# A change to a kernel

A Trainium2 kernel in raw Bass. Each change is traced through the code before it is run; then its result is given, and at the end why.

## The inputs

From the reference program:

~~~python
kernel_name = 'mk_flamingo_gated_d2_seqx_r8_b1e6e2'
~~~

The reference program's inputs, by name, type and shape:

~~~text
x: float32 [4, 256, 256]
ctx_512: float32 [4, 256, 64]
g_xattn: float32 [2]
g_ffn: float32 [2]
L0_xattn_Wq: float32 [64, 64]
L0_xattn_Wk: float32 [64, 64]
L0_xattn_gamma_raw: float32 []
L0_ffn_Wr: float32 [16, 256]
L0_ffn_br: float32 [16]
L0_ffn_W1: float32 [1024, 256]
L0_ffn_W2: float32 [256, 1024]
L1_xattn_Wq: float32 [2048, 256]
L1_xattn_w_kc_q: float32 [16, 128, 192]
L1_xattn_w_kc_kv: float32 [16, 128, 64]
L1_xattn_W_qr: float32 [16, 192, 64]
L1_xattn_W_kr: float32 [16, 64, 64]
L1_xattn_Wo: float32 [256, 2048]
L1_ffn_router_w: float32 [32, 256]
L1_ffn_e_bias: float32 [32]
L1_ffn_W_gate: float32 [32, 256, 128]
L1_ffn_W_up: float32 [32, 256, 128]
L1_ffn_W_down: float32 [32, 128, 256]
L1_ffn_shared_gate: float32 [256, 256]
L1_ffn_shared_up: float32 [256, 256]
L1_ffn_shared_down: float32 [256, 256]
~~~

## The kernel

This version passes the check below. Parts that the changes do not touch are left out, as marked.

~~~python
from contextlib import ExitStack
import concourse.bass as bass
import numpy as np
from concourse import mybir
F32 = mybir.dt.float32
F16 = mybir.dt.float16
ALU = mybir.AluOpType
ACT = mybir.ActivationFunctionType
AX = mybir.AxisListType
P = 128
B, S, D = 4, 256, 256
T = B * S
NT = T // P
# ... lines 14 to 21 left out
H, HK, DQ, R = 16, 128, 192, 64
HALF = DQ // 2
PAIRS = H // 2
# ... lines 25 to 36 left out
class Norm:
    def __init__(self, sem, name, size):
        self.size = size
        self.stats, self.aggr, self.var = sem(name + "_stats"), sem(name + "_aggr"), sem(name + "_var")
        self.std, self.rstd, self.xn = sem(name + "_std"), sem(name + "_rstd"), sem(name + "_xn")
def norm_stats(dve, g, nm, q):
# ... lines 43 to 49 left out
    dve.tensor_scalar(g.var[:, n * q:n * q + n], g.mv[:, n * q:n * q + n, 1], LN_EPS, None,
                      ALU.add).then_inc(nm.var, 1)
# ... lines 52 to 55 left out
def norm_inverse(dve, g, nm, q):
    n = nm.size
    dve.wait_ge(nm.std, q + 1)
    dve.reciprocal(g.rstd[:, n * q:n * q + n], g.std[:, n * q:n * q + n]).then_inc(nm.rstd, 1)
def norm_apply(eng, g, nm, q):
    n = nm.size
    eng.wait_ge(nm.rstd, q + 1)
    for t in range(n * q, n * q + n):
        eng.tensor_scalar(g.XN[:, t, :], g.X[:, t, :], g.mv[:, t, 0:1], g.rstd[:, t:t + 1],
                          ALU.subtract, ALU.mult).then_inc(nm.xn, 1)
# ... lines 66 to 72 left out
FOLDS = 6
FOLD_SPLIT = (0, 1, 5)
UP = 64.0
UPW = 256.0
UPP = 256.0
# ... lines 78 to 143 left out
def stage_first_layer(nc, g, i):
    with ExitStack() as ctx:
        sb = lambda name, shape, dt=F32: ctx.enter_context(nc.sbuf_tensor(name, shape, dt))
        sem = lambda name: ctx.enter_context(nc.semaphore(name))
# ... lines 148 to 183 left out
        d_x, d_ctx, d_wqk, d_raw, d_rope = map(sem, ["d_x", "d_ctx", "d_wqk", "d_raw", "d_rope"])
        d_w1, d_w2, d_wr, d_br, d_sh = map(sem, ["d_w1", "d_w2", "d_wr", "d_br", "d_sh"])
        id_zero, id_ok, kv_mul, kv_sum, kv_ok, kvp_ok, lg_fill = map(
            sem, ["id_zero", "id_ok", "kv_mul", "kv_sum", "kv_ok", "kvp_ok", "lg_fill"])
        filled, hi_ok, emptied, at_ps = map(sem, ["filled", "hi_ok", "emptied", "at_ps"])
        tanh_ok, gam_ok, max_ok, rep_ok, a_ok, xa_ok = map(
            sem, ["tanh_ok", "gam_ok", "max_ok", "rep_ok", "a_ok", "xa_ok"])
        sim_ok, mix_ok, split_ok, fold_a, fold_b = map(sem, ["sim_ok", "mix_ok", "split_ok", "fold_a", "fold_b"])
        (xt_ps, xt_ok, lg_ps, lg_ok, top_ok, mark_ok, mk_ok, h_ps, gelu_ok, mask_ps, ms_ok, ht_ok, y_ps, x2_ok,
         x2t_ps, xh_ok, xl_ok) = map(
            sem, ["xt_ps", "xt_ok", "lg_ps", "lg_ok", "top_ok", "mark_ok", "mk_ok", "h_ps", "gelu_ok", "mask_ps",
                  "ms_ok", "ht_ok", "y_ps", "x2_ok", "x2t_ps", "xh_ok", "xl_ok"])
        n0, n1, n2 = Norm(sem, "n0", NT), Norm(sem, "n1", 2), Norm(sem, "n2", 2)
# ... lines 197 to 211 left out
        with nc.Block() as block:
            @block.sync
            def _(sp):
# ... lines 215 to 235 left out
                for r in range(2, 4):
                    sp.wait_ge(filled, N_FOLD + FOLDS * (r - 1))
                    load_pair(sp, g, i, r, r % 2)
            @block.gpsimd
            def _(pool):
# ... lines 241 to 253 left out
                pool.tensor_tensor(lt(kc), lt(CT), tab(ck, 0, DC), ALU.mult).then_inc(kv_mul, 1)
                pool.tensor_tensor(lt(ks)[:, :, :, 0:q], lt(CT)[:, :, :, q:DC], tab(sk, 0, q),
                                   ALU.mult).then_inc(kv_mul, 1)
                pool.tensor_tensor(lt(ks)[:, :, :, q:DC], lt(CT)[:, :, :, 0:q], tab(sk, q, DC),
                                   ALU.mult).then_inc(kv_mul, 1)
                pool.wait_ge(kv_mul, 3)
                pool.tensor_tensor(g.KV[:, :, 0, :], kc[:, :, :], ks[:, :, :], ALU.add).then_inc(kv_sum, 1)
# ... lines 261 to 264 left out
                for t in range(NT):
                    pool.tensor_scalar(XA[:, t, :], g.X[:, t, :], mix[:, 1, t:t + 1], mix[:, 2, t:t + 1],
                                       ALU.mult, ALU.add).then_inc(xa_ok, 1)
                def masked(b, n):
# ... lines 269 to 273 left out
                    pool.tensor_tensor(HT[b % 2][:, 2 * n:2 * n + 2, :], GL[u % 2][:, :, :], MS[u % 2][:, :, :],
                                       ALU.mult).then_inc(ht_ok, 1)
                pool.wait_ge(kvp_ok, 1)
                pool.tensor_tensor(g.KVP[:, 1, :, :], g.KV[:, :, 0, :], g.KVP[:, 0, :, :],
                                   ALU.subtract).then_inc(kvp_ok, 1)
                def fold_second(k):
                    r, f = k // FOLDS, k % FOLDS
                    if f in FOLD_SPLIT:
# ... lines 282 to 285 left out
                        pool.tensor_tensor(lo, FS[:, 0:w], hi, ALU.subtract).then_inc(fold_b, 1)
# ... lines 287 to 292 left out
            def _(pe):
# ... lines 294 to 374 left out
                def fold(k):
                    r, f = k // FOLDS, k % FOLDS
                    wait_empty(pe, N_FOLD + k - (2 if f >= 4 else 4))
                    if f == 0:
                        pe.wait_ge(g.d_w[r], DW)
                    fold_product(pe, g, r, f, fold_bank(k)).then_inc(filled, 1)
                def mask(b, n):
# ... lines 382 to 384 left out
                    for o in range(2):
                        for j in range(2):
                            for c in range(2):
                                block_no = 2 * (2 * n + o) + c
                                pick = MK[:, 2 * b + j, block_no:block_no + 1].broadcast_to([P, BLK])
                                mm = pe.matmul(g.ps[BLK * c:BLK * c + BLK, MB, S * o + j * P:S * o + (j + 1) * P],
# ... lines 391 to 408 left out
                for k in range(FOLDS):
                    if k == FOLDS // 2:
                        symmetric(0)
                    fold(k)
                for b in range(B):
# ... lines 414 to 416 left out
                    if b == 0:
                        for k in range(FOLDS, 2 * FOLDS):
                            fold(k)
                    norm_turn(pe, g, n1, b, g.ps[:, TB, :]).then_inc(xt_ps, 1)
                    pe.wait_ge(xt_ok, b + 1)
                    if b == 0:
                        wait_empty(pe, N_FOLD + 2 * FOLDS - 1)
# ... lines 424 to 429 left out
                    for n in range(UNITS):
# ... lines 431 to 433 left out
                        for o in range(2):
                            for k in range(KT):
                                mm = pe.matmul(g.ps[:, HB + u % 2, S * o:S * o + S],
# ... lines 437 to 454 left out
            def _(act):
# ... lines 456 to 458 left out
                def context(h):
                    act.activation(CTT[:, 512 * h:512 * h + 512], bank(N_CTX[h])[0:DC, :],
                                   ACT.Copy).then_inc(emptied, 1)
                def projection(h):
                    act.activation(V[:, 512 * h:512 * h + 512], bank(N_V[h])[0:DC, :], ACT.Copy,
                                   scale=1.0 / 16.0).then_inc(emptied, 1)
                def similarity(b):
                    o = bank(N_SIM[b])
                    act.activation(SIM[:, 2 * b:2 * b + 2, :], o, ACT.Copy).then_inc(sim_ok, 1)
                    act.activation(SIG[:, 2 * b:2 * b + 2, :], o, ACT.Sigmoid).then_inc(emptied, 1)
                context(0)
                act.activation(GT[:, :], bank(N_G)[0:DC, 0:DC], ACT.Copy).then_inc(emptied, 1)
# ... lines 471 to 480 left out
                for k in range(KT):
                    for h in range(2):
                        act.activation(W1T[:, k, 512 * h:512 * h + 512], bank(N_W1 + 2 * k + h),
                                       ACT.Copy).then_inc(emptied, 1)
                for q in range(4):
                    act.activation(W2T[:, 2 * q:2 * q + 2, :], bank(N_W2 + q), ACT.Copy).then_inc(emptied, 1)
                o = bank(N_WR)
                act.activation(WrT[:, :, :], o[:, 0:KT * NBLK], ACT.Copy)
                act.activation(g.rwT[:, :, :], o[:, S:S + KT * E], ACT.Copy).then_inc(emptied, 1)
                for h in range(2):
                    act.activation(g.KH[:, 512 * h:512 * h + 512], bank(N_KV + h), ACT.Copy,
                                   scale=-1.0).then_inc(hi_ok, 1)
                for n in range(3):
                    act.activation(g.shT[:, n, :, :], bank(N_SH + n), ACT.Copy,
                                   scale=UPW if n == 2 else 1.0).then_inc(emptied, 1)
                def fold(k):
                    r, f = k // FOLDS, k % FOLDS
                    act.wait_ge(filled, N_FOLD + k + 1)
                    o = fold_bank(k)
                    if f in FOLD_SPLIT:
                        w = 2 * DQ if f < 2 else D
                        fold_keep(act, g, r, r, f, o).then_inc(fold_a, 1)
                        split_no = len(FOLD_SPLIT) * r + FOLD_SPLIT.index(f)
                        if split_no >= 1:
                            act.wait_ge(fold_b, split_no)
                        act.activation(FS[:, 0:w], o[:, 0:w], ACT.Copy, scale=UP).then_inc(emptied, 1)
                    else:
                        fold_keep(act, g, r, r, f, o).then_inc(emptied, 1)
# ... lines 509 to 516 left out
                def mask(b, n):
                    u = UNITS * b + n
                    act.wait_ge(mask_ps, u + 1)
                    act.activation(MS[u % 2][:, :, :], g.ps[:, MB, :], ACT.Copy).then_inc(ms_ok, 1)
                def second_norm(b):
                    act.wait_ge(x2t_ps, b + 1)
                    act.activation(g.XH[:, :, S * b:S * b + S], g.ps[:, UB, :].rearrange("p (k s) -> p k s", k=KT),
                                   ACT.Copy).then_inc(xh_ok, 1)
                for k in range(FOLDS):
                    fold(k)
                for b in range(B):
                    norm_root(act, g, n1, b)
                    if b == 0:
                        for k in range(FOLDS, 2 * FOLDS):
                            fold(k)
                    act.wait_ge(xt_ps, b + 1)
                    act.activation(XT[b % 2][:, :, :], g.ps[:, TB, :], ACT.Copy).then_inc(xt_ok, 1)
# ... lines 534 to 544 left out
            def _(dve):
                def first(b):
                    dve.wait_ge(at_ps, b + 1)
                    dve.wait_ge(xa_ok, 2 * b + 2)
                    for j in range(2):
                        t = 2 * b + j
                        dve.scalar_tensor_tensor(out=g.X[:, t, :], in0=g.ps[:, AB, S * j:S * j + S],
                                                 scalar=gam[:, 3:4], in1=XA[:, t, :], op0=ALU.mult,
                                                 op1=ALU.add).then_inc(g.x_done, 1)
                    dve.wait_ge(g.x_done, 2 * b + 2)
                    norm_stats(dve, g, n1, b)
                def route(b):
# ... lines 557 to 561 left out
                    dve.tensor_tensor(LG[:, t, FILL:], g.ps[:, AB, 0:2 * NBLK].rearrange("p (t n) -> p t n", t=2),
                                      br[:, :].unsqueeze(1).broadcast_to([P, 2, NBLK]), ALU.add).then_inc(lg_ok, 1)
# ... lines 564 to 573 left out
                def second(b):
                    dve.wait_ge(y_ps, b + 1)
                    for j in range(2):
                        t = 2 * b + j
                        dve.scalar_tensor_tensor(out=g.X[:, t, :], in0=g.ps[:, YB, D * j:D * j + D],
                                                 scalar=g.gate[:, 2:3], in1=g.X[:, t, :], op0=ALU.mult,
                                                 op1=ALU.add).then_inc(x2_ok, 1)
                    dve.wait_ge(x2_ok, 2 * b + 2)
                    norm_stats(dve, g, n2, b)
                def rest(b):
                    dve.wait_ge(xh_ok, b + 1)
                    dve.tensor_tensor(g.XL[:, :, S * b:S * b + S], g.ps[:, UB, :].rearrange("p (k s) -> p k s", k=KT),
                                      g.XH[:, :, S * b:S * b + S], ALU.subtract).then_inc(xl_ok, 1)
                def kv_rest():
                    for h in range(2):
                        dve.wait_ge(hi_ok, h + 1)
                        dve.scalar_tensor_tensor(out=g.KL[:, 512 * h:512 * h + 512], in0=g.ps[:, (N_KV + h) % 4, :],
                                                 scalar=-1.0, in1=g.KH[:, 512 * h:512 * h + 512], op0=ALU.mult,
                                                 op1=ALU.subtract).then_inc(split_ok, 1)
                def mixture():
                    dve.wait_ge(tanh_ok, 2)
                    dve.tensor_scalar(gam[:, 1:2], gam[:, 0:1], -1.0, 1.0, ALU.mult, ALU.add).then_inc(gam_ok, 1)
                    dve.tensor_scalar(gam[:, 3:4], gam[:, 0:1], g.gate[:, 0:1], 0.5, ALU.mult,
                                      ALU.mult).then_inc(gam_ok, 1)
                    norm_inverse(dve, g, n0, 0)
                    dve.wait_ge(gam_ok, 2)
                    dve.tensor_scalar(gam[:, 2:3], gam[:, 1:2], g.gate[:, 0:1], None, ALU.mult).then_inc(gam_ok, 1)
                    dve.wait_ge(gam_ok, 3)
                    dve.wait_ge(n0.rstd, 1)
                    dve.tensor_scalar(mix[:, 0, :], g.rstd[:, :], gam[:, 2:3], None, ALU.mult).then_inc(mix_ok, 1)
                    dve.wait_ge(mix_ok, 1)
                    dve.tensor_scalar(mix[:, 1, :], mix[:, 0, :], 1.0, None, ALU.add).then_inc(mix_ok, 1)
                    dve.tensor_tensor(mix[:, 2, :], g.mv[:, :, 0], mix[:, 0, :], ALU.mult).then_inc(mix_ok, 1)
                    dve.wait_ge(mix_ok, 3)
                    dve.tensor_scalar(mix[:, 2, :], mix[:, 2, :], -1.0, None, ALU.mult).then_inc(mix_ok, 1)
                dve.wait_ge(d_x, 32)
                norm_stats(dve, g, n0, 0)
                for b in range(B):
# ... lines 612 to 642 left out
                    for j in range(2):
# ... lines 644 to 647 left out
                        dve.scalar_tensor_tensor(out=A[:, t, :], in0=SIM[:, t, :],
                                                 scalar=m8[:, j, ROUNDS - 1, last:last + 1],
                                                 in1=SIG[:, t, :], op0=ALU.is_ge, op1=ALU.mult).then_inc(a_ok, 1)
                first(B - 1)
                norm_inverse(dve, g, n1, B - 1)
                norm_apply(dve, g, n1, B - 1)
                rest(B - 3)
                second(B - 2)
                route(B - 1)
                norm_inverse(dve, g, n2, B - 2)
                norm_apply(dve, g, n2, B - 2)
                rest(B - 2)
                second(B - 1)
                norm_inverse(dve, g, n2, B - 1)
                norm_apply(dve, g, n2, B - 1)
                rest(B - 1)
def stage_latent_attention(nc, g, i):
    with ExitStack() as ctx:
        sb = lambda name, shape, dt=F32: ctx.enter_context(nc.sbuf_tensor(name, shape, dt))
        sem = lambda name: ctx.enter_context(nc.semaphore(name))
        two = lambda name, shape: [sb(f"{name}{u}", shape) for u in range(2)]
        two16 = lambda name, shape: [sb(f"{name}{u}", shape, F16) for u in range(2)]
        TM = two("TM", [HALF, 4, 512])
        RO = sb("RO", [HALF, 2, 2, 2, 512])
        Q = [two16(f"Q{h}", [P, T]) for h in range(2)]
        HI = [slice(0, DC), slice(DC, P)]
# ... lines 674 to 694 stand in the diff
        def pairs(eng, step, cross):
            for t in HEAD:
                step(0, 0, t, True, False)
            with eng.Fori(0, (PAIRS - 2) // 2, 1) as it:
                for u in range(2):
                    for t in TILES:
                        step(it * 2 + u, u, t, True, True)
                    for t in HEAD:
                        cross(it * 2 + (u + 1), 1 - u, t, True, True)
            for t in TILES:
                step(PAIRS - 2, 0, t, True, False)
            for t in HEAD:
                cross(PAIRS - 1, 1, t, False, False)
            for t in TILES:
                step(PAIRS - 1, 1, t, False, False)
        with nc.Block() as block:
            @block.sync
            def _(sp):
                with sp.Fori(0, PAIRS // 2 - 2, 1) as it:
                    for u in range(2):
                        r = it * 2 + (4 + u)
                        sp.wait_ge(fold_ps, it * 12 + (DONE + 6 * (u + 1)))
                        load_pair(sp, g, i, r, u)
            @block.tensor
            def _(pe):
                def fold(r, u, f):
                    pe.wait_ge(fold_ok, 6 * r + (f + FOLD0))
                    if f == 0:
                        pe.wait_ge(g.d_w[u], (r + (2 - u)) * (DW // 2))
                    fold_product(pe, g, u, f, g.ps[:, FO, :]).then_inc(fold_ps, 1)
                def queries(q, u, t):
                    n, h, a = t // 4, t // 2 % 2, t % 2
                    pe.wait_ge(rope_ok, 8 * q + (t - 1 + ROPE0))
                    pe.wait_ge(fold_ok, 6 * q + (2 + FOLD0))
# ... lines 729 to 731 left out
                                           cx[:, k, h * DQ + a * HALF:h * DQ + (a + 1) * HALF],
                                           xx[:, k, 512 * n:512 * n + 512], start=(k == 0 and m == 0),
                                           stop=(k == KT - 1 and m == 2))
                    mm.then_inc(q_ps, 1)
                def to_context(q, u, n):
                    pe.wait_ge(sum_ok, 8 * q + (4 * n + 4 + SUM0))
                    pe.wait_ge(fold_ok, 6 * q + (5 + FOLD0))
                    pe.wait_ge(qc_ok, 2 * q + (n + QC0))
                    for a in range(2):
                        for h in range(2):
                            mm = pe.matmul(g.ps[DC * h:DC * h + DC, QP, :], g.M[u][:, 2 * h + a, :],
                                           RO[:, n, h, a, :], start=(a == 0), stop=(a == 1))
                    mm.then_inc(qc_ps, 1)
                def scores(p, u, t):
                    pe.wait_ge(qc_ok, 2 * p + (t // 4 + 1 + QC0))
                    pe.wait_ge(exp_ok, 8 * p + (t - 1 + EXP0))
                    for h in range(2):
                        for m, kx in enumerate((g.KH, g.KL)):
                            mm = pe.matmul(g.ps[:, SC + t % 2, S * h:S * h + S], Q[h][u][:, t * P:(t + 1) * P],
                                           kx[:, S * (t // 2):S * (t // 2) + S], start=(m == 0), stop=(m == 1))
                    mm.then_inc(s_ps, 1)
# ... lines 753 to 758 stand in the diff
                            mm = pe.transpose(o[:, (4 * part + j) * P:(4 * part + j + 1) * P],
                                              PHL[t % 2][:, part, j // 2, (j % 2) * P:(j % 2 + 1) * P],
                                              g.ident16[:, :])
# ... lines 762 to 773 stand in the diff
                    output_share(pe, g, t // 2, range(0, 4) if t % 2 == 0 else range(4, PAIRS - 1))
                def step(p, u, t, asks, folds):
                    scores(p, u, t)
                    if asks:
                        queries(p + 1, 1 - u, t)
                    else:
                        shares(t)
                    if t == 1:
                        to_context(p, u, 1)
                    if t == AHEAD and asks:
                        to_context(p + 1, 1 - u, 0)
                    if folds and t >= 3:
                        fold(p + 2, u, t - 3)
                    if t in (3, 5, 7):
                        attend(p, t // 2 - 1)
                    if t >= 1:
                        turn(p, t - 1)
                def cross(p, u, t, asks, folds):
                    scores(p, u, t)
                    if asks:
                        queries(p + 1, 1 - u, t)
                    else:
                        if t == 0:
                            pe.wait_ge(rope_ok, 8 * PAIRS + ROPE0)
                            pe.wait_ge(cx_ok, 4 * p - 2 + CXOK0)
                        shares(t)
                    if t == 0:
                        if folds:
                            fold(p + 1, 1 - u, FOLDS - 1)
                        turn(p - 1, LAST)
                    else:
                        to_context(p, u, 1)
                        attend(p - 1, B - 1)
                        turn(p, 0)
                pe.wait_ge(credit, 1)
                for t in range(NT):
                    queries(0, 0, t)
                    if t == FIRST:
                        to_context(0, 0, 0)
                pairs(pe, step, cross)
                turn(PAIRS - 1, LAST)
                attend(PAIRS - 1, B - 1)
            @block.scalar
            def _(act):
                def fold(r, u, f):
                    act.wait_ge(fold_ps, 6 * r + (f + 1))
                    fold_keep(act, g, r, u, f, g.ps[:, FO, :]).then_inc(fold_hi if f in FOLD_SPLIT else fold_ok, 1)
                def to_context(q, u, n):
                    act.wait_ge(qc_ps, 2 * q + (n + 1 + QCPS0))
                    for h in range(2):
                        act.activation(Q[h][u][HI[h], 512 * n:512 * n + 512], g.ps[HI[h], QP, :],
# ... lines 825 to 841 stand in the diff
                    act.activation(g.XCH[:, bass.ds(p, 1), S * b:S * b + S], g.ps[:, CXB, 0:S],
                                   ACT.Copy, scale=1.0 / UPP).then_inc(cx_hi, 1)
                def step(p, u, t, asks, folds):
                    softmax(p, t)
                    if t == 1:
                        to_context(p, u, 1)
                    if t == AHEAD and asks:
                        to_context(p + 1, 1 - u, 0)
                    if folds and t >= 3:
# ... lines 851 to 856 stand in the diff
                    softmax(p, t)
# ... lines 858 to 867 stand in the diff
                pairs(act, step, cross)
                turned(PAIRS - 1, LAST)
                attended(PAIRS - 1, B - 1)
            @block.gpsimd
            def _(pool):
# ... lines 873 to 898 stand in the diff
                def rotate(q, t):
                    st, a = t // 2, t % 2
                    dve.wait_ge(q_ps, 8 * q + (t + 1))
                    dve.wait_ge(sum_ok, 8 * q + (2 * st - 2 + SUM0))
                    batches = lambda x: x.rearrange("p (b s) -> p b s", b=2)
                    over = lambda x: x.unsqueeze(1).broadcast_to([HALF, 2, S])
                    src = batches(g.ps[0:HALF, QA + a, :])
                    c, s = (0, 1) if a == 0 else (3, 2)
                    dve.tensor_tensor(batches(TM[st % 2][:, c, :]), src, over(g.cosq[:, a, :]), ALU.mult)
                    dve.tensor_tensor(batches(TM[st % 2][:, s, :]), src, over(g.sinq[:, 1 - a, :]),
                                      ALU.mult).then_inc(rope_ok, 1)
                def fold(r, u, f):
                    if f in FOLD_SPLIT:
                        dve.wait_ge(fold_hi, 3 * r + (FOLD_SPLIT.index(f) + 1))
                        fold_rest(dve, g, r, u, f, g.ps[:, FO, :]).then_inc(fold_ok, 1)
                def to_context(q, u, n):
                    cols = slice(512 * n, 512 * n + 512)
                    dve.wait_ge(qc_hi, 4 * q + (2 * n + 2))
                    for h in range(2):
                        m = dve.tensor_tensor(Q[h][u][HI[1 - h], cols], g.ps[HI[h], QP, :], Q[h][u][HI[h], cols],
                                              ALU.subtract)
                    m.then_inc(qc_ok, 1)
                def attended(p, b):
                    dve.wait_ge(cx_hi, 4 * p + (b + 1))
                    cols = slice(S * b, S * b + S)
                    dve.scalar_tensor_tensor(out=g.XCL[:, bass.ds(p, 1), cols], in0=g.ps[:, CXB, 0:S],
                                             scalar=1.0 / UPP, in1=g.XCH[:, bass.ds(p, 1), cols], op0=ALU.mult,
                                             op1=ALU.subtract).then_inc(cx_ok, 1)
                def lowest(p, t):
                    dve.wait_ge(s_ps, 8 * p + (t + 1))
                    dve.tensor_reduce(low[:, t % 2, :], g.ps[:, SC + t % 2, :].rearrange("p (h s) -> p h s", h=2),
# ... lines 930 to 974 stand in the diff
                for t in range(NT):
                    rotate(0, t)
# ... lines 977 to 984 stand in the diff
        sb = lambda name, shape, dt=F32: ctx.enter_context(nc.sbuf_tensor(name, shape, dt))
        sem = lambda name: ctx.enter_context(nc.semaphore(name))
        RING = 5
        GF, EF = 8 - TOP_G, 8 - TOP_E
        EP = ST_T * EPT
        eb = sb("eb", [P, E])
        EG = [sb(f"EG{n}", [P, EPT, KT, EI]) for n in range(RING)]
        EU = [sb(f"EU{n}", [P, EPT, KT, EI]) for n in range(RING)]
        ED = [sb(f"ED{n}", [P, EPT, D]) for n in range(RING)]
        XP = sb("XP", [P, 2, NT, D], F16)
        SG = sb("SG", [P, NT, E])
        SBI = sb("SBI", [P, NT, E])
        hl = sb("hl", [P, 2, NT * GROUPS, 2])
        tp = sb("tp", [P, 4, NT * GROUPS])
        GB = sb("GB", [P, NT, GF + GROUPS])
        GR = sb("GR", [P, NT, GF + GROUPS])
        g8 = sb("g8", [P, NT, 8])
        gm = sb("gm", [P, NT, GROUPS])
        mz = sb("mz", [P, NT, E])
        MB = sb("MB", [P, NT, EF + E])
# ... lines 1005 to 1007 left out
        MKb = sb("MKb", [P, NT, E], F16)
# ... lines 1009 to 1014 left out
        WP = sb("WP", [P, NT, 2, EP], F16)
# ... lines 1016 to 1018 left out
        tri = sb("tri", [P, P], F16)
        ones = sb("ones", [P, P], F16)
        own = sb("own", [P, EPT])
        SM = sb("SM", [P, NT, E * CAP], F16)
        STT = g.wide[:, :, :].rearrange("p a n -> p (a n)").bitcast(F16)[:, 0:ST_T * T].rearrange(
# ... lines 1024 to 1031 left out
        YP = sb("YP", [P, ST_T, 2, D], F16)
        count = lambda n: min(EPT, E - EPT * n)
        d_eb, stored, out_ps, gate_ok, xt_ps, xt = map(sem, ["d_eb", "stored", "out_ps", "gate_ok", "xt_ps3", "xt3"])
        n3 = Norm(sem, "n3", 2)
        d_e = [sem(f"d_e{n}") for n in range(RING)]
        (c_fill, iota_ok, iotf_ok, tri0, tri_ok, own_ok, rl_ps, sg_ok, gu_sh, sl_ok, hs_ok) = map(
            sem, ["c_fill", "iota_ok", "iotf_ok", "tri0", "tri_ok", "own_ok", "rl_ps",
                  "sg_ok", "gu_sh", "sl_ok", "hs_ok"])
        (rt, mk_ok, w_ok, wp_a, wp_b, cnt_ps, place_ok, s_ok, xp_a, xp_b, xg_ps, xg_act, xg_dve, ws_ps,
         ws_ok) = map(
            sem, ["rt", "mk_ok2", "w_ok", "wp_a", "wp_b", "cnt_ps", "place_ok", "s_ok", "xp_a", "xp_b",
                  "xg_ps", "xg_act", "xg_dve", "ws_ps", "ws_ok"])
        (gu_ps, se_ok, hp_ok, st_ps, st_ok, y_ps, yh_ok, yl_ok, acc_ps, fin_ok, hp0) = map(
            sem, ["gu_ps", "se_ok", "hp_ok", "st_ps", "st_ok", "y_ps2", "yh_ok", "yl_ok",
# ... lines 1046 to 1053 left out
        with nc.Block() as block:
# ... lines 1055 to 1088 left out
            def _(pe):
                def output(t):
                    if t >= 4:
                        pe.wait_ge(g.x_done, NT + t - 3)
                    output_share(pe, g, t, range(PAIRS - 1 if t < 4 else 0, PAIRS)).then_inc(out_ps, 1)
# ... lines 1094 to 1133 left out
                for t in range(NT):
                    pe.wait_ge(s_ok, t + 1)
                    for (k, c), bank in zip(gathers, GBANK):
                        a, z = chunks[c]
                        for part in range(2):
                            mm = pe.matmul(g.ps[:, bank, 0:z - a], XP[:, part, t, k * P:(k + 1) * P],
                                           SM[:, t, a:z], start=(t == 0 and part == 0),
                                           stop=(t == NT - 1 and part == 1))
# ... lines 1142 to 1164 left out
                def turn(n):
# ... lines 1166 to 1168 left out
                    o = g.ps[0:m, STB + n % 2, :].bitcast(F16)
# ... lines 1170 to 1203 left out
                def scatter(t, n):
                    m = CAP * count(n)
                    for part in range(2):
                        mm = pe.matmul(acc(t), STT[0:m, n, t * P:(t + 1) * P], YP[0:m, n, part, :], start=False,
                                       stop=(n == ST_T - 1 and part == 1), skip_group_check=True)
# ... lines 1209 to 1219 left out
            def _(act):
                def turned_norm(q):
                    act.wait_ge(xt_ps, q + 1)
                    act.activation(g.XT[:, :, S * q:S * q + S],
                                   g.ps[:, 4 + q % 2, :].rearrange("p (k s) -> p k s", k=KT),
                                   ACT.Copy).then_inc(xt, 1)
                    act.wait_ge(n3.xn, 2 * q + 2)
                    act.activation(XP[:, 0, 2 * q:2 * q + 2, :], g.XN[:, 2 * q:2 * q + 2, :], ACT.Copy,
                                   scale=UP).then_inc(xp_a, 1)
# ... lines 1229 to 1245 left out
                act.activation(WP[:, :, 0, 0:E], W[:, :, :], ACT.Copy, scale=UPW).then_inc(wp_a, 1)
                act.wait_ge(xg_ps, 1)
                for n, ((k, c), bank) in enumerate(zip(gathers, GBANK)):
                    if n % 2 == 0:
                        a, z = chunks[c]
                        act.activation(XG[:, k, a:z], g.ps[:, bank, 0:z - a], ACT.Copy,
                                       scale=1.0 / UP).then_inc(xg_act, 1)
                def results(n):
# ... lines 1254 to 1257 left out
                    act.activation(YP[0:m, n, 0, :], g.ps[0:m, Y + n % 2, 0:D], ACT.Copy,
                                   scale=wslot[0:m, n:n + 1]).then_inc(yh_ok, 1)
                def turned(n):
                    m = CAP * count(n)
                    act.wait_ge(st_ps, n + 1)
                    act.wait_ge(st_ok, n)
                    act.activation(STT[0:m, n, :], g.ps[0:m, STB, :].bitcast(F16), ACT.Copy).then_inc(st_ok, 1)
                turned(0)
                for n in range(ST_T):
# ... lines 1267 to 1273 left out
                    if n % 2 == 0 and n + 2 < ST_T:
                        turned(n + 2)
                results(ST_T - 1)
            @block.vector
            def _(dve):
# ... lines 1279 to 1285 left out
                dve.tensor_reduce(own[:, :], id3, AX.X, ALU.add).then_inc(own_ok, 1)
                link(dve.tensor_scalar(fin_gate[:, :], g.gate[:, 3:4], 1.0 / UPW, None, ALU.mult))
                link(dve.tensor_scalar(out_gate[:, :], g.gate[:, 1:2], 1.0 / UP, None, ALU.mult))
                def second_part(q):
                    t = slice(2 * q, 2 * q + 2)
                    dve.wait_ge(xp_a, q + 1)
                    dve.scalar_tensor_tensor(out=XP[:, 1, t, :], in0=g.XN[:, t, :], scalar=UP, in1=XP[:, 0, t, :],
                                             op0=ALU.mult, op1=ALU.subtract).then_inc(xp_b, 1)
                for t in range(NT):
                    dve.wait_ge(out_ps, t + 1)
                    dve.scalar_tensor_tensor(out=g.X[:, t, :], in0=g.ps[:, OUT_BANKS[t % 4], 0:D], scalar=out_gate[:, 0:1],
                                             in1=g.X[:, t, :], op0=ALU.mult, op1=ALU.add).then_inc(g.x_done, 1)
# ... lines 1298 to 1304 left out
                def shared(n):
                    h, o = shared_steps[n]
                    dve.wait_ge(sl_ok, n + 1)
                    dve.tensor_tensor(HS[:, o, 512 * h:512 * h + 512], SL[n % 2][:, :],
                                      g.ps[:, 2 * (n % 2) + 1, :], ALU.mult).then_inc(hs_ok, 1)
# ... lines 1310 to 1366 left out
                dve.tensor_scalar(W[:, :, :], WR_[:, :, :], ROUTE_SCALE, None, ALU.mult).then_inc(w_ok, 1)
                shared(3)
                dve.wait_ge(cnt_ps, 1)
                dve.scalar_tensor_tensor(out=place[:, :, :],
                                         in0=g.ps[:, 5, 0:NT * E].rearrange("p (t e) -> p t e", t=NT),
                                         scalar=1.0, in1=MK[:, :, :], op0=ALU.add,
                                         op1=ALU.mult).then_inc(place_ok, 1)
                dve.wait_ge(w_ok, 1)
                dve.wait_ge(wp_a, 1)
                dve.scalar_tensor_tensor(out=WP[:, :, 1, 0:E], in0=W[:, :, :], scalar=UPW, in1=WP[:, :, 0, 0:E],
                                         op0=ALU.mult, op1=ALU.subtract).then_inc(wp_b, 1)
# ... lines 1378 to 1385 left out
                for n, ((k, c), bank) in enumerate(zip(gathers, GBANK)):
                    if n % 2 == 1:
                        a, z = chunks[c]
                        dve.tensor_scalar(XG[:, k, a:z], g.ps[:, bank, 0:z - a], 1.0 / UP, None,
                                          ALU.mult).then_inc(xg_dve, 1)
# ... lines 1391 to 1394 left out
                dve.tensor_reduce(wslot[0:SLOTS, :], ws[0:SLOTS].rearrange("p n a j -> p n (a j)"), AX.X,
                                  ALU.add).then_inc(ws_ok, 1)
                def second(n):
                    m = CAP * count(n)
                    dve.wait_ge(yh_ok, n + 1)
                    dve.scalar_tensor_tensor(out=YP[0:m, n, 1, :], in0=g.ps[0:m, Y + n % 2, 0:D],
                                             scalar=wslot[0:m, n:n + 1], in1=YP[0:m, n, 0, :], op0=ALU.mult,
                                             op1=ALU.subtract).then_inc(yl_ok, 1)
                def turned(n):
                    m = CAP * count(n)
                    dve.wait_ge(st_ps, n + 1)
                    dve.wait_ge(st_ok, n)
                    dve.tensor_copy(STT[0:m, n, :], g.ps[0:m, STB + 1, :].bitcast(F16)).then_inc(st_ok, 1)
                turned(1)
                dve.wait_ge(hp0, 2)
                for n in range(ST_T):
# ... lines 1411 to 1415 left out
                    dve.tensor_tensor(HP[n % 2][:, 0:c, 0:CAP],
                                      SE[n % 2][:, 0:m].rearrange("p (j w) -> p j w", j=c),
                                      g.ps[:, GU + n % 2, SLOTS:SLOTS + m].rearrange("p (j w) -> p j w", j=c),
                                      ALU.mult).then_inc(hp_ok, 1)
# ... lines 1420 to 1424 left out
                for b in range(B):
                    dve.wait_ge(acc_ps, 2 * b + 2)
                    for t in (2 * b, 2 * b + 1):
                        dve.scalar_tensor_tensor(out=g.X[:, t, :], in0=g.ps[:, ACC + b, D * (t % 2):D * (t % 2) + D],
                                                 scalar=fin_gate[:, 0:1], in1=g.X[:, t, :], op0=ALU.mult,
                                                 op1=ALU.add).then_inc(fin_ok, 1)
def store_x(nc, g, out):
    with nc.semaphore("stored") as stored, nc.Block() as block:
# ... lines 1433 to 1436 left out
def build(nc, i, out, stages=4):
    g = Shared()
    with ExitStack() as ctx:
        sb = lambda name, shape, dt=F32: ctx.enter_context(nc.sbuf_tensor(name, shape, dt))
        sem = lambda name: ctx.enter_context(nc.semaphore(name))
        g.ps = ctx.enter_context(nc.psum_tensor("ps", [P, 8, 512], F32))
# ... lines 1443 to 1455 left out
        g.d_ropeq = sem("d_ropeq")
        g.x_done = sem("x_done")
        with ExitStack() as middle:
            mb = lambda name, shape, dt=F32: middle.enter_context(nc.sbuf_tensor(name, shape, dt))
# ... lines 1460 to 1464 left out
            two = lambda name, shape, dt=F32: [mb(f"{name}{u}", shape, dt) for u in range(2)]
# ... lines 1466 to 1471 left out
            g.d_w = [sem("d_w_even"), sem("d_w_odd")]
# ... lines 1473 to 1483 left out
def rope_tables():
    def table(width):
        inv = (1.0 / 10000.0 ** (np.arange(0, width, 2, dtype=np.float32) / np.float32(width))).astype(np.float32)
# ... lines 1487 to 1507 left out
~~~

## The check

Each version is built for the chip and then run in the instruction-level simulator with its race detector on. The run must end, and the outputs must be finite and agree with the reference within bounds. A version can fail by a data race, a semaphore race, a deadlock, NaN or inf, wrong values, a read of memory that it has not written, or a refusal by the build. The simulator fills memory that was never written with NaN and refuses most reads of bytes that still belong to an earlier tile. The race detector takes semaphore waits and drains, with what follows from them, as order. Queue order serves between TensorE's matmuls and transposes, except in the row-tile case below; on another engine it does not order a compute instruction's write after an earlier compute instruction's read, whatever the distance. It also counts as data races, when nothing orders them, two engines on one PSUM bank and 32-partition quadrant, reads included; two matmuls from different row tiles of one tiling mode into one bank and quadrant; and two Pool instructions in which different Q7 cores both read or both write the same 16 partitions, the cores being counted from each operand's start partition. A wait on an engine's compute instruction covers its earlier compute instructions. Most reads of SBUF or PSUM bytes last written under another tensor's name are refused, padding included.

## Change 1, to the kernel above

~~~diff
--- before.py
+++ after.py
@@ -674,21 +674,23 @@
         low = sb("low", [P, 2, 2])
         PB = two("PB", [P, 2, S])
         tot = sb("tot", [P, 2, 2])
-        low_tot = sb("low_tot", [P, 2, 2])
+        part_tot = sb("part_tot", [P, 2, 2])
         inv = sb("inv", [P, 2, 2])
+        PBN = two("PBN", [P, 2, S])
         PHL = two16("PHL", [P, 2, 2, S])
-        PTS = two16("PTS", [P, 8, 2 * P])
+        PTS = two16("PTS", [P, 2, 4, 2 * P])
         FIRST, AHEAD = 5, 6
         QA, QP, SC, PTB, CXB, FO = 0, 2, 3, 5, 6, 7
         (q_ps, rope_ok, sum_ok, qc_ps, qc_ok, s_ps, low_ok, exp_ok, inv_ok, norm_ok, t_ps, t_ok, cx_ps, cx_ok,
-         fold_ps, fold_ok, credit, fold_hi, qc_hi, cx_hi, tot_ok, rem_ok) = map(sem, [
+         fold_ps, fold_ok, credit, fold_hi, qc_hi, cx_hi, tot_ok, hi_ok, rem_ok, tl_ok) = map(sem, [
              "q_ps", "rope_ok", "sum_ok", "qc_ps", "qc_ok", "s_ps", "low_ok", "exp_ok", "inv_ok", "norm_ok",
              "t_ps", "t_ok", "cx_ps", "cx_ok", "fold_ps", "fold_ok", "credit", "fold_hi", "qc_hi",
-             "cx_hi", "tot_ok", "rem_ok"])
-        EXP0, ROPE0, TPS0, TOK0, CXPS0, CXOK0, QC0, QCPS0, SUM0, FOLD0, REM0 = 2, 2, 2, 1, 2, 1, 1, 2, 4, 1, 2
+             "cx_hi", "tot_ok", "p_hi", "rem_ok", "tl_ok"])
+        EXP0, ROPE0, TPS0, TOK0, CXPS0, CXOK0, QC0, QCPS0, SUM0, FOLD0, NORM0, REM0 = 2, 2, 2, 1, 2, 1, 1, 2, 4, 1, 2, 2
         DONE, NSPLIT = 2 * FOLDS, len(FOLD_SPLIT)
         starts = [(exp_ok, EXP0), (rope_ok, ROPE0), (t_ps, TPS0), (t_ok, TOK0), (cx_ps, CXPS0), (cx_ok, CXOK0),
-                  (qc_ok, QC0), (qc_ps, QCPS0), (sum_ok, SUM0), (rem_ok, REM0),
+                  (qc_ok, QC0), (qc_ps, QCPS0), (sum_ok, SUM0), (norm_ok, NORM0), (tl_ok, TOK0),
+                  (rem_ok, REM0),
                   (fold_ok, DONE + FOLD0), (fold_ps, DONE), (fold_hi, 2 * NSPLIT)]
         HEAD, TILES = range(0, 2), range(2, NT)
         LAST = NT - 1
@@ -753,6 +755,7 @@
                 def turn(p, t):
                     pe.wait_ge(rem_ok, 8 * p + (t + 1 + REM0))
                     pe.wait_ge(t_ok, 8 * p + (t + TOK0))
+                    pe.wait_ge(tl_ok, 8 * p + (t + TOK0))
                     o = g.ps[:, PTB, :].bitcast(F16)
                     for part in range(2):
                         for j in range(4):
@@ -762,12 +765,13 @@
                     mm.then_inc(t_ps, 1)
                 def attend(p, b):
                     pe.wait_ge(t_ok, 8 * p + (2 * b + 2 + TOK0))
+                    pe.wait_ge(tl_ok, 8 * p + (2 * b + 2 + TOK0))
                     pe.wait_ge(cx_ok, 4 * p + (b + CXOK0))
                     for j in range(2):
                         for m, (kv, part) in enumerate(((0, 0), (0, 1), (1, 0))):
                             for h in range(2):
                                 mm = pe.matmul(g.ps[DC * h:DC * h + DC, CXB, 0:S], g.KVP[:, kv, 2 * b + j, :],
-                                               PTS[b % 2][:, 4 * part + 2 * h + j, :], start=(j == 0 and m == 0),
+                                               PTS[b % 2][:, part, 2 * h + j, :], start=(j == 0 and m == 0),
                                                stop=(j == 1 and m == 2))
                     mm.then_inc(cx_ps, 1)
                 def shares(t):
@@ -825,17 +829,24 @@
                                        ACT.Copy).then_inc(qc_hi, 1)
                 def softmax(p, t):
                     act.wait_ge(low_ok, 8 * p + (t + 1))
-                    act.wait_ge(rem_ok, 8 * p + (t - 1 + REM0))
+                    act.wait_ge(norm_ok, 8 * p + (t - 1 + NORM0))
                     for h in range(2):
                         e = act.activation(PB[t % 2][:, h, :], g.ps[:, SC + t % 2, h * S:(h + 1) * S], ACT.Exp,
                                            bias=low[:, t % 2, h:h + 1], scale=-1.0,
                                            accum_out=tot[:, t % 2, h:h + 1])
                     e.then_inc(exp_ok, 1)
+                def rounded(p, t):
+                    act.wait_ge(inv_ok, 8 * p + (t + 1))
+                    act.wait_ge(t_ps, 8 * p + (t - 1 + TPS0))
+                    for h in range(2):
+                        e = act.activation(PHL[t % 2][:, 0, h, :], PB[t % 2][:, h, :], ACT.Copy,
+                                           scale=inv[:, t % 2, h:h + 1])
+                    e.then_inc(hi_ok, 1)
                 def turned(p, t):
                     act.wait_ge(t_ps, 8 * p + (t + 1 + TPS0))
                     act.wait_ge(cx_ps, 4 * p + (t // 2 - 1 + CXPS0))
-                    act.activation(PTS[t // 2 % 2][:, :, (t % 2) * P:(t % 2 + 1) * P],
-                                   g.ps[:, PTB, :].bitcast(F16).rearrange("p (j n) -> p j n", j=8),
+                    act.activation(PTS[t // 2 % 2][:, 0, :, (t % 2) * P:(t % 2 + 1) * P],
+                                   g.ps[:, PTB, :].bitcast(F16)[:, 0:512].rearrange("p (j n) -> p j n", j=4),
                                    ACT.Copy).then_inc(t_ok, 1)
                 def attended(p, b):
                     act.wait_ge(cx_ps, 4 * p + (b + 1 + CXPS0))
@@ -851,6 +862,7 @@
                         fold(p + 2, u, t - 3)
                     if t in (3, 5, 7):
                         attended(p, t // 2 - 1)
+                    rounded(p, t)
                     if t >= 1:
                         turned(p, t - 1)
                 def cross(p, u, t, asks, folds):
@@ -858,10 +870,12 @@
                     if t == 0:
                         if folds:
                             fold(p + 1, 1 - u, FOLDS - 1)
+                        rounded(p, 0)
                         turned(p - 1, LAST)
                     else:
                         to_context(p, u, 1)
                         attended(p - 1, B - 1)
+                        rounded(p, 1)
                         turned(p, 0)
                 act.wait_ge(credit, 1)
                 to_context(0, 0, 0)
@@ -873,26 +887,43 @@
                 for s, v in starts:
                     pool.sem_inc(s, v)
                 pool.sem_inc(credit, 2)
-                def rotated(q, st):
+                def rotated(q, st, a):
                     n, h, tm = st // 2, st % 2, TM[st % 2]
-                    pool.wait_ge(rope_ok, 8 * q + (2 * st + 2 + ROPE0))
-                    pool.wait_ge(qc_ps, 2 * q + (n + QCPS0 - 1))
-                    pool.tensor_tensor(RO[:, n, h, 0, :], tm[:, 0, :], tm[:, 2, :], ALU.subtract).then_inc(sum_ok, 1)
-                    pool.tensor_tensor(RO[:, n, h, 1, :], tm[:, 3, :], tm[:, 1, :], ALU.add).then_inc(sum_ok, 1)
+                    if a == 0:
+                        pool.wait_ge(rope_ok, 8 * q + (2 * st + 2 + ROPE0))
+                        pool.wait_ge(qc_ps, 2 * q + (n + QCPS0 - 1))
+                        pool.tensor_tensor(RO[:, n, h, 0, :], tm[:, 0, :], tm[:, 2, :],
+                                           ALU.subtract).then_inc(sum_ok, 1)
+                    else:
+                        pool.tensor_tensor(RO[:, n, h, 1, :], tm[:, 3, :], tm[:, 1, :], ALU.add).then_inc(sum_ok, 1)
                 def normalise(p, t):
                     pool.wait_ge(inv_ok, 8 * p + (t + 1))
-                    pool.wait_ge(t_ps, 8 * p + (t - 1 + TPS0))
-                    pool.tensor_tensor(PHL[t % 2][:, 0, :, :], PB[t % 2][:, :, :],
+                    pool.wait_ge(rem_ok, 8 * p + (t - 1 + REM0))
+                    pool.tensor_tensor(PBN[t % 2][:, :, :], PB[t % 2][:, :, :],
                                        inv[:, t % 2, :].unsqueeze(2).broadcast_to([P, 2, S]),
                                        ALU.mult).then_inc(norm_ok, 1)
+                def remainder(p, t):
+                    pool.wait_ge(norm_ok, 8 * p + (t + 1 + NORM0))
+                    pool.wait_ge(hi_ok, 8 * p + (t + 1))
+                    pool.tensor_tensor(PHL[t % 2][:, 1, :, :], PBN[t % 2][:, :, :], PHL[t % 2][:, 0, :, :],
+                                       ALU.subtract).then_inc(rem_ok, 1)
                 def step(p, u, t, asks, folds):
                     normalise(p, t)
-                    if asks and t % 2 == 1:
-                        rotated(p + 1, t // 2)
+                    remainder(p, t)
+                    if t % 2 == 0 and t > 0 and asks:
+                        rotated(p + 1, t // 2 - 1, 1)
+                    if t % 2 == 1 and asks:
+                        rotated(p + 1, t // 2, 0)
                 def cross(p, u, t, asks, folds):
-                    step(p, u, t, asks, folds)
+                    normalise(p, t)
+                    remainder(p, t)
+                    if t == 0:
+                        rotated(p, 3, 1)
+                    elif asks:
+                        rotated(p + 1, 0, 0)
                 for st in range(4):
-                    rotated(0, st)
+                    for a in range(2):
+                        rotated(0, st, a)
                 pairs(pool, step, cross)
             @block.vector
             def _(dve):
@@ -930,45 +961,42 @@
                                       AX.X, ALU.min).then_inc(low_ok, 1)
                 def inverse(p, t):
                     dve.wait_ge(exp_ok, 8 * p + (t + 1 + EXP0))
-                    dve.tensor_scalar(low_tot[:, t % 2, :], tot[:, t % 2, :], 1.0 / UPP, None,
+                    dve.tensor_scalar(part_tot[:, t % 2, :], tot[:, t % 2, :], 1.0 / UPP, None,
                                       ALU.mult).then_inc(tot_ok, 1)
                     dve.wait_ge(tot_ok, 8 * p + (t + 1))
-                    dve.reciprocal(inv[:, t % 2, :], low_tot[:, t % 2, :]).then_inc(inv_ok, 1)
-                def remainder(p, t):
-                    dve.wait_ge(norm_ok, 8 * p + (t + 1))
-                    for h in range(2):
-                        m = dve.scalar_tensor_tensor(out=PHL[t % 2][:, 1, h, :], in0=PB[t % 2][:, h, :],
-                                                     scalar=inv[:, t % 2, h:h + 1], in1=PHL[t % 2][:, 0, h, :],
-                                                     op0=ALU.mult, op1=ALU.subtract)
-                    m.then_inc(rem_ok, 1)
+                    dve.reciprocal(inv[:, t % 2, :], part_tot[:, t % 2, :]).then_inc(inv_ok, 1)
+                def turned(p, t):
+                    dve.wait_ge(t_ps, 8 * p + (t + 1 + TPS0))
+                    dve.wait_ge(cx_ps, 4 * p + (t // 2 - 1 + CXPS0))
+                    dve.tensor_copy(PTS[t // 2 % 2][:, 1, :, (t % 2) * P:(t % 2 + 1) * P],
+                                    g.ps[:, PTB, :].bitcast(F16)[:, 512:1024].rearrange("p (j n) -> p j n", j=4)
+                                    ).then_inc(tl_ok, 1)
                 def step(p, u, t, asks, folds):
                     lowest(p, t)
+                    if t >= 2:
+                        turned(p, t - 2)
+                    inverse(p, t)
+                    if asks:
+                        rotate(p + 1, t)
                     if t == 2:
                         to_context(p, u, 1)
                     if t == LAST and asks:
                         to_context(p + 1, 1 - u, 0)
                     if folds and t in (4, 5):
                         fold(p + 2, u, t - 4)
-                    if asks:
-                        rotate(p + 1, t)
                     if t in (4, 6):
                         attended(p, t // 2 - 2)
-                    if t >= 1:
-                        remainder(p, t - 1)
-                    inverse(p, t)
                 def cross(p, u, t, asks, folds):
                     lowest(p, t)
+                    turned(p - 1, NT - 2 + t)
+                    inverse(p, t)
                     if asks:
                         rotate(p + 1, t)
                     if t == 0:
                         attended(p - 1, B - 2)
-                        remainder(p - 1, LAST)
+                        if folds:
+                            fold(p + 1, 1 - u, FOLDS - 1)
                     else:
-                        remainder(p, 0)
-                    inverse(p, t)
-                    if t == 0 and folds:
-                        fold(p + 1, 1 - u, FOLDS - 1)
-                    if t == 1:
                         attended(p - 1, B - 1)
                 dve.wait_ge(credit, 1)
                 dve.wait_ge(g.d_ropeq, 32)
@@ -977,8 +1005,9 @@
                     if t == FIRST + 1:
                         to_context(0, 0, 0)
                 pairs(dve, step, cross)
-                remainder(PAIRS - 1, LAST)
                 attended(PAIRS - 1, B - 2)
+                for t in (NT - 2, LAST):
+                    turned(PAIRS - 1, t)
                 attended(PAIRS - 1, B - 1)
 def stage_moe(nc, g, i, out):
     with ExitStack() as ctx:
~~~

### Trace

1. The hunks, in order.
- Allocations: `low_tot` is renamed `part_tot`; new `PBN` (two fp32 [P,2,S]); `PTS` goes from [P,8,2P] to [P,2,4,2P]; new semaphores `hi_ok` (named "p_hi") and `tl_ok`; `norm_ok` is preloaded with NORM0=2, `tl_ok` with TOK0=1.
- PE `turn`: adds a wait on `tl_ok`.
- PE `attend`: adds a wait on `tl_ok`; `PTS` gets the new index.
- ACT `softmax`: the wait on `rem_ok` becomes a wait on `norm_ok`. New `rounded` writes `PHL[..][:,0]`. `turned` now copies only F16 columns 0:512 of bank PTB into `PTS` part 0.
- ACT `step` and `cross`: calls to `rounded`.
- Pool: `rotated` is split by `a`; `normalise` writes `PBN`; new `remainder` writes `PHL[..][:,1]`; new order in `step` and `cross`.
- DVE: `remainder` is removed; new `turned` copies F16 columns 512:1024 of bank PTB into `PTS` part 1; `step` and `cross` are reordered.
- DVE tail: two `turned` calls.

2. Bank PTB = 5. Write n = 8p+t. PE `turn` transposes into `g.ps[:, PTB, :].bitcast(F16)`, 8 blocks of 128 F16 columns, 1024 × 2 B = 2 KiB, one whole bank, and ends with `mm.then_inc(t_ps, 1)`. After turn n, `t_ps` = n+1+2.
Before the change the bank had one reader. Now it has two:
- ACT: `act.wait_ge(t_ps, 8 * p + (t + 1 + TPS0))`, `act.wait_ge(cx_ps, ...)`, then a read of `[:, 0:512]` on all 128 partitions.
- DVE: `dve.wait_ge(t_ps, 8 * p + (t + 1 + TPS0))`, `dve.wait_ge(cx_ps, ...)`, then a read of `[:, 512:1024]` on all 128 partitions.
The Trainium skill, "PSUM — Partial Sum Buffer", states that two engines on one bank and quadrant collide even when both only read and the columns are disjoint. The check counts this as a data race. The question is whether any chain of waits orders the two reads.

3. Tile n=0. ACT order: HEAD `step` t=0: softmax(0,0), rounded(0,0). Step t=1: softmax(0,1), to_context(0,0,1), rounded(0,1), turned(0,0). Step t=2: softmax(0,2), and so on.
DVE order: t=0: lowest 0, inverse 0, rotate(1,0). t=1: lowest 1, inverse 1, rotate(1,1). t=2: lowest(0,2), turned(0,0), inverse 2.
- Is the ACT read before the DVE read? DVE turned(0,0) waits `t_ps` ≥ 3 and `cx_ps` ≥ 1 (preloaded 2). `t_ps` = 3 comes from PE turn(0,0), which waits `rem_ok` ≥ 3, `t_ok` ≥ 1 and `tl_ok` ≥ 1; the last two are preloads. Earlier DVE waits: `exp_ok` ≥ 4 is softmax(0,1), issued before ACT turned(0,0). `s_ps` ≥ 3 is PE scores(0,2), which waits `exp_ok` ≥ 3 and `qc_ok` ≥ 2 and follows turn(0,0) on PE. The first PE wait for `t_ok` ≥ 2 is in turn(0,1), after scores(0,2). No wait on the DVE path reaches ACT turned(0,0).
- Is the DVE read before the ACT read? ACT turned(0,0) waits the same two values. Its earlier waits: `low_ok` ≥ 2, `inv_ok` ≥ 2 (inverse 1), `qc_ps`, `norm_ok` ≥ 2 (preload). Each DVE instruction covered there is issued before DVE turned(0,0). `tl_ok` is waited on by PE alone.
Neither direction is ordered. Both reads are released by the same `t_ps` increment, on the same bank and all four quadrants. This is a bank conflict by the rule of the check, whatever the timing.

4. A middle tile repeats it: n=13 (p=1, t=5). ACT reads in step 6, DVE in step 7 after lowest(1,7), that is scores(1,7). PE before that: step 6 holds turn(1,5), waiting `t_ok` ≥ 14, which is ACT turned of n=12 only. Tile 13 stays unordered. The tail `turned(PAIRS - 1, t)` on DVE has the same two waits as ACT's and nothing more.

5. Does a deadlock come before tile 0's reads? Pool prologue: increments, then rotated(0,st,a) for all four st, each `a == 0` waiting `rope_ok` from DVE `rotate(0,t)`. `sum_ok` reaches 4+8 = 12. PE to_context(0,0,1) at t=1 needs 8+4 = 12: met. Chain for tile 0: scores → lowest → softmax (`norm_ok` ≥ 1, preload 2) → inverse → normalise (`rem_ok` ≥ 1, preload 2; `norm_ok` becomes 3) and rounded (`t_ps` ≥ 1; `hi_ok` becomes 1) → remainder (`norm_ok` ≥ 3, `hi_ok` ≥ 1; `rem_ok` becomes 3) → turn(0,0). DVE's earlier items: rotate(1,0) and rotate(1,1) need `q_ps` 9, 10 and `sum_ok` ≥ 10. PE scores(0,1) needs `exp_ok` ≥ 2 and `qc_ok` ≥ 2·0+0+1+1 = 2, given by DVE to_context(0,0,0) in the prologue. scores(0,2) also needs `qc_ok` ≥ 2. So both reads of step 3 are reached.

6. Later progress. PE step 2 turn(0,1) needs `tl_ok` ≥ 2, from DVE turned(0,0), which needs only scores(0,2) and turn(0,0), both earlier on PE. attend(0,0) at t=3 needs `tl_ok` ≥ 3, DVE turned(0,1) in DVE step 3 after lowest(0,3); inverse 2 and rotate(1,2) before it depend on earlier PE work. rotated(1,3,1) now falls in Pool cross(1,t=0), ahead of PE to_context(1,1,1) at cross t=1 needing `sum_ok` ≥ 20 = 4+16. DVE rotate(2,0) needs 18, given by rotated(1,2,1) at Pool t=6: count 12+6 = 18. No cycle appears on these trips.

7. `PB` reuse. softmax n+2 overwrites `PB[t % 2]` after `norm_ok` ≥ n+3, which is normalise n. The other reader is ACT `rounded` n on the same engine, where queue order does not count. Chain: rounded n → `hi_ok` → remainder n → `rem_ok` → turn n. softmax n+2 waits `low_ok` of n+2, from scores n+2. turn n is issued in PE step n+1, before scores n+2, with its wait `rem_ok` ≥ n+3 ahead of it. That closes the write after read. The same path orders inverse n+2's write of `inv` after its readers, through `exp_ok`.

8. `PBN` and `PHL`. normalise n waits `rem_ok` ≥ n+1, remainder n−2, the last reader of that slot. rounded n waits `t_ps` ≥ n+1, turn n−2, and remainder inherits it through `hi_ok`. `PHL` part 0 is read by remainder after the `hi_ok` wait. `PTS` part 1 is written before attend by `tl_ok` ≥ 2b+3. Index `[part, 2h+j]` matches the old `4*part+2h+j`. An SBUF total cannot be formed; `PBN` adds 2 × 2 KiB per partition, and several allocation lines are left out.

9. rotated with `a == 1` has no wait of its own; it follows the `a == 0` waits on the same queue. `TM` reuse by rotate waits `sum_ok` ≥ 8q+2st+2, which for q=1, st=2 is 14, the `a == 1` increment of st=0. The reader has finished by then.

10. Weighing. The one fault found is the pair of unordered reads of bank 5 by ScalarE and VectorE, present from tile 0 on every schedule and reached with no deadlock before it. An SBUF refusal from 4 KiB more is possible but not shown. The forecast is a data race, a PSUM bank conflict between ACT `turned` and DVE `turned`.

Verdict before the run: it fails with a data race (chance of passing: 4 in 100).

### Result

The version failed with a data race.

~~~text
PsumBankConflict: PSUM bank conflict (core 0): DVE READ(ps) and the earlier Activation READ(ps) both use PSUM bank 5, partitions 0-31, and nothing orders them: the earlier instruction is Activation instruction #112 and engine DVE is only synchronized with Activation instructions through #107.
Prior Instruction I-3100 : ACT Activation wait:S[cx_ps]>=1 out=[dt.float16@PTS0_set:[[2048, 128], [256, 4], [1, 128]]] in=[dt.float16@ps_set+5120:[[8192, 128], [1, 512]], 0, 1, 0] func=ActivationFunctionType.Copy  update:S[t_ok]++1
Current Instruction I-4148 : DVE TensorCopy wait:S[cx_ps]>=R[DVE_tmp_4145] out=[dt.float16@PTS0_set+1024:[[2048, 128], [256, 4], [1, 128]]] in=[dt.float16@ps_set+5632:[[8192, 128], [1, 512]]]  update:S[tl_ok]++1
~~~

## Trying a fix

Step 3 found this: Activation #112 reading ps+5120 is ACT `turned`, and I-4148 reading ps+5632 is DVE `turned`, both bank 5. A repair must order the pair; DVE waiting for ACT's `t_ok` suits, since ACT issues its read one step earlier.

~~~diff
--- before.py
+++ after.py
@@ -967,5 +967,5 @@
                     dve.reciprocal(inv[:, t % 2, :], part_tot[:, t % 2, :]).then_inc(inv_ok, 1)
                 def turned(p, t):
-                    dve.wait_ge(t_ps, 8 * p + (t + 1 + TPS0))
+                    dve.wait_ge(t_ok, 8 * p + (t + 1 + TOK0))
                     dve.wait_ge(cx_ps, 4 * p + (t // 2 - 1 + CXPS0))
                     dve.tensor_copy(PTS[t // 2 % 2][:, 1, :, (t % 2) * P:(t % 2 + 1) * P],
~~~

After ACT `turned` of tile n, `t_ok` is n+2, the value DVE now awaits; ACT's own `t_ps` wait still orders both reads after the transposes. `tl_ok` orders the next tile. The main new risk is a deadlock, but ACT's read in step n+1 needs DVE work only through step n+1, while DVE's read is in step n+2. Cross steps and the tail keep that lead. A hidden second fault remains possible. Chance of passing: 87 in 100.

The patched version passed the check.

The patched version passed; it was not run on a chip. The run bears out the added order and the forecast that no deadlock follows. The patch cures the fault: VectorE reads bank 5 only after ScalarE's copy of the same tile has completed. It gives up only the overlap of those two reads, which the rule forbids, and the split of the copy stays. No other printed place shows the same slip.

## Why change 1 failed

The rule comes from the message and agrees with the Trainium skill, "PSUM — Partial Sum Buffer": two engines on one bank and quadrant collide, reads against reads and disjoint columns included. A chip would be harmed if the reads overlap: that page reports a collision error and wrong read data. Before the change ACT `turned` read the whole bank alone, so PE's wait on `t_ok` was enough.

The trace in hindsight. The forecast of the trace was right, and step 3 decided it. Step 8 could form no SBUF total, since allocation lines are left out, and step 10 left an SBUF refusal possible; the runs settle that, since the kernel built and ran with `PBN`. The first run reached the reads of bank 5, as step 5 said it would. The trace named no second fault, and the pass of the patched version shows none behind the first.

To carry over. When two engines use one PSUM bank in the same 32-partition quadrant, reads included, check that a wait, direct or through a chain, orders one access after the other has completed; a shared wait on the producer and disjoint columns do not order them.
